# A change to a kernel

A Trainium2 kernel in raw Bass. Each change is traced through the code before it is run; then its result is given, and at the end why.

## The inputs

From the reference program:

~~~python
kernel_name = 'mk_decoder_preln_d1_seqx_r8_5bf762'
~~~

The reference program's inputs, by name, type and shape:

~~~text
x: float32 [32, 128, 128]
ctx_1024: float32 [32, 128, 128]
fside_Bx16xSxS2_0: float32 [32, 16, 128, 128]
fside_SxS2_0: float32 [128, 128]
mask_BxS2_bf0: bool [32, 128]
L0_attn_Wq: float32 [128, 128]
L0_attn_Wk: float32 [128, 128]
L0_attn_Wv: float32 [128, 128]
L0_attn_Wf: float32 [128, 256]
L0_attn_g_norm_w: float32 [32]
L0_attn_Wo: float32 [128, 128]
L0_xattn_Wq: float32 [128, 128]
L0_xattn_bq: float32 [128]
L0_xattn_Wk: float32 [128, 128]
L0_xattn_bk: float32 [128]
L0_xattn_Wv: float32 [128, 128]
L0_xattn_bv: float32 [128]
L0_xattn_Wo: float32 [128, 128]
L0_xattn_bo: float32 [128]
L0_ffn_wi: float32 [512, 128]
L0_ffn_bi: float32 [512]
L0_ffn_wo: float32 [128, 512]
L0_ffn_bo: float32 [128]
L0_ffn_lora_A: float32 [8, 16, 128]
L0_ffn_lora_B: float32 [8, 512, 16]
L0_ffn_gate_w: float32 [8, 128]
L0_ffn_gate_b: float32 [8]
~~~

## The kernel

This version passes the check below. Parts that the changes do not touch are left out, as marked.

~~~python
import concourse.bass as bass
from concourse import mybir
from contextlib import ExitStack
B, T, D = 32, 128, 128
GH, GK, GM = 4, 32, 64
XH, XD = 16, 8
XG = 4
NI = XH // XG
F, E, R = 512, 8, 16
FC = F // 128
PAIRS = B // 2
GROUP = 4
GROUPS = B // GROUP
# ... lines 14 to 16 left out
def need(engine, semaphore, count):
    if isinstance(count, int) and count <= 0:
        return
    engine.wait_ge(semaphore, count)
# ... lines 21 to 25 left out
def named(only):
    return lambda flag, name: flag and (only is None or name in only)
def upto(count, most):
    return min(count, most) if isinstance(count, int) else count
def decoder(nc, x, ctx_in, fside, amask, kmask, g_wq, g_wk, g_wv, g_wf, g_norm, g_wo,
# ... lines 31 to 35 left out
    with stack:
# ... lines 37 to 40 left out
        X = sb("X", [128, B, D])
# ... lines 42 to 75 left out
        kmask_sb = sb("kmask_sb", [128, B * 128], u8)
        la_raw = sb("la_raw", [128, 128])
        gw_raw = sb("gw_raw", [E, 128])
        woT = sb("woT", [128, FC, 128])
        laT = sb("laT", [128, 128])
        gwT = sb("gwT", [128, E])
        bi_col = sb("bi_col", [128, FC])
        neg_bi = sb("neg_bi", [128, FC])
# ... lines 84 to 87 left out
        before = sb("before", [128, E, E])
        P = sb("c_P", [128, 2, XH, 128])
        spare = P[:].rearrange("p q (n c) t -> p (q n) c t", c=FC)
# ... lines 91 to 93 left out
        NT = GROUP * 128
# ... lines 95 to 112 left out
        banks = stack.enter_context(nc.psum_tensor("banks", [128, 8, 512], fp32))
# ... lines 114 to 130 left out
        out_d = out.rearrange("b t d -> t b d")
        X_PARTS = ((0, 2), (2, 4), (4, 8), (8, 16), (16, 24), (24, 32))
        def bank(i):
            return banks[:, i, :]
        def x_part(sp, i):
            lo, hi = X_PARTS[i]
            sp.dma_start(X[:, lo:hi, :], x_d[:, lo:hi, :]).then_inc(s_x[i], 16)
        def setup_sync(sp):
            x_part(sp, 0)
            for src, lo in ((g_wq, 0), (g_wk, 128), (g_wf, 256)):
                sp.dma_start(g_wqkf[:, lo:lo + src.shape[1]], src).then_inc(s_gw, 16)
            sp.dma_start(g_wv_sb[:], g_wv).then_inc(s_gw, 16)
            x_part(sp, 1)
            sp.dma_start(wi_raw, wi.rearrange("(c p) d -> p c d", p=128)).then_inc(s_fw, 16)
            sp.dma_start(lb_in.rearrange("p c k -> p (c k)").rearrange("p (e n) -> p e n", e=E),
                         lora_b.rearrange("e (p c) r -> p e (c r)", c=FC)).then_inc(s_fw, 16)
            sp.dma_start(wo_raw, wo.rearrange("d (c f) -> d c f", c=FC)).then_inc(s_fw, 16)
            sp.dma_start(la_raw[:], lora_a.rearrange("e r d -> (e r) d")).then_inc(s_fw, 16)
            sp.dma_start(gw_raw[:], gate_w).then_inc(s_fw, 16)
            for c in range(FC):
                sp.dma_start(bi_col[:, c:c + 1], bi[c * 128:(c + 1) * 128, None]).then_inc(s_small, 16)
            sp.dma_start(fbo_row[:], bo[None, :]).then_inc(s_small, 16)
            sp.dma_start(gb_sb[:], gate_b[None, :].broadcast_to([128, E])).then_inc(s_small, 16)
            x_part(sp, 2)
            sp.dma_start(g_wo_raw[:], g_wo).then_inc(s_go, 16)
            for h in range(GH):
                sp.dma_start(g_norm_col[GK * h:GK * h + GK, :], g_norm[:, None]).then_inc(s_go, 16)
            for i in range(3, 6):
                x_part(sp, i)
            sp.dma_start(kmask_sb[:], kmask.rearrange("b s -> (b s)")[None, :].broadcast_to([128, B * 128])).then_inc(s_km, 16)
# ... lines 161 to 167 left out
        GW, GO, XW, FW, SMALL = 16 * 4, 16 * 5, 16 * 9, 16 * 5, 16 * (FC + 2)
# ... lines 169 to 201 left out
        def setup_lora(pool):
            pool.wait_ge(s_fw, FW)
            nc.gpsimd.tensor_copy(lb_raw.rearrange("p c (e r) -> p c e r", r=R),
                                  lb_in.rearrange("p c k -> p (c k)").rearrange("p (e c r) -> p c e r", e=E, c=FC)).then_inc(s_lb, 1)
# ... lines 206 to 218 left out
        def setup_tensor_1(pe):
            pe.wait_ge(s_fw, FW)
            turn_weights((bank(7)[:, 128 * c:128 * c + 128], wi_raw[:, c, :], ident[:]) for c in range(FC))
            turn_weights(((bank(3)[:, 0:128], la_raw[:], ident[:]), (bank(3)[:, 128:128 + E], gw_raw[:], ident[0:E, 0:E])))
            turn_weights((bank(5)[:, 128 * c:128 * c + 128], wo_raw[:, c, :], ident[:]) for c in range(FC))
            pe.wait_ge(s_lb, 1)
            places = bank(4).rearrange("k (p c) -> k c p", c=FC)
            turn_weights((places[:, c, :], lb_raw[:, c, :], ident[:]) for c in range(FC))
        def setup_tensor_2(pe):
# ... lines 228 to 233 left out
            for c in range(FC):
                nc.tensor.matmul(bank(6)[:, 128:256], bi_wide[:, c, :], woT[:, c, :], start=(c == 0), stop=False)
            nc.tensor.matmul(bank(6)[:, 128:256], twos[:], fbo_row[:], start=False, stop=True).then_inc(s_wT, 1)
        def setup_vector_0(dve):
# ... lines 238 to 243 left out
            nc.vector.tensor_copy(bi_wide, bi_col[:, :, None].broadcast_to([128, FC, 128])).then_inc(s_dconst, 1)
# ... lines 245 to 251 left out
        def setup_vector_1(dve):
            dve.wait_ge(s_wT, 4)
            nc.vector.tensor_copy(woT[:].rearrange("p i d -> p (i d)"), bank(5)).then_inc(s_wcopy, 1)
# ... lines 255 to 302 left out
        def inner(ap, n):
            return ap[:, :, None].broadcast_to([128, ap.shape[1], n])
        def gsa_tensor(pe, t, par, gate, turn, intra, mix, finish, ahead, only=None):
# ... lines 306 to 328 left out
            def values():
# ... lines 330 to 383 left out
            def outputs():
# ... lines 385 to 402 left out
            on = named(only)
            if on(intra, "attention"):
                attention()
            if on(mix, "turned"):
# ... lines 407 to 411 left out
            if on(intra, "logits"):
                slot_logits()
            if on(gate, "inputs"):
                x_turned()
            if on(mix, "mix"):
                slot_mix()
            if on(gate, "gates"):
                queries_keys_gates()
            if on(turn, "values"):
                values()
            if on(mix, "outputs"):
                outputs()
# ... lines 424 to 427 left out
        def gsa_normalise(act, p):
            need(act, G["neg"], p + 1)
            need(act, G["xTp"], p)
            for b in range(2):
                last = nc.scalar.activation(xn[:, b, :], X[:, 2 * p + b, :] if isinstance(p, int) else
                                            X[:, bass.ds(2 * p + b, 1), :].rearrange("p a d -> p (a d)"),
                                            ACT.Identity, bias=neg_mean[:, b:b + 1], scale=rstd[:, b:b + 1])
            last.then_inc(G["xn"], 1)
        def gsa_scalar(act, t, par, gate, turn, intra, mix, finish, ahead, only=None):
# ... lines 437 to 447 left out
            def logs():
                need(act, G["exp1"], t + 1)
                nc.scalar.activation(wk[:], wk[:], ACT.Ln, bias=1.0).then_inc(G["ln"], 1)
# ... lines 451 to 481 left out
            def outputs():
# ... lines 483 to 486 left out
            def root_logs():
# ... lines 488 to 490 left out
                nc.scalar.activation(rt[:], bank(2)[:, 0:256], ACT.Ln, bias=slot_eps[:, 0:1]).then_inc(G["rt"], 1)
            def roots():
# ... lines 493 to 496 left out
            on = named(only)
            if on(turn, "decays"):
                decays()
            if on(mix, "turned"):
                weights_turned()
            if on(finish, "roots"):
                root_logs()
            if on(turn, "gates"):
                sigmoids()
            if on(finish, "roots"):
                roots()
            if on(gate, "inputs"):
# ... lines 509 to 511 left out
            if on(ahead, "normalise"):
# ... lines 513 to 515 left out
            if on(gate, "gates"):
                absolutes()
            if on(gate, "gates"):
                exps()
            if on(gate, "gates"):
                logs()
            if on(mix, "outputs"):
                outputs()
# ... lines 524 to 533 left out
        def gsa_vector(dve, t, par, gate, turn, intra, mix, finish, ahead, only=None):
# ... lines 535 to 567 left out
            def slot_maxima():
# ... lines 569 to 574 left out
                nc.vector.tensor_tensor(lg[:], lgp, inner(mx[:], GM), ALU.subtract).then_inc(G["shift"], 1)
# ... lines 576 to 591 left out
            def values():
# ... lines 593 to 596 left out
            def add_to_stream():
                p = t - 4
                need(dve, G["y"], p + 1)
                x1 = X[:, bass.ds(2 * p, 2), :]
                nc.vector.tensor_tensor(x1, bank(3)[:, 0:256].rearrange("p (b d) -> p b d", b=2), x1, ALU.add).then_inc(G["x1"], 1)
            def statistics():
                gsa_stats(dve, t + 1)
            on = named(only)
            if on(intra, "attention"):
                causal_attention()
            if on(ahead, "statistics"):
                statistics()
            if on(turn, "silu"):
                silu()
            if on(intra, "logits"):
                slot_logits()
            if on(intra, "logits"):
# ... lines 614 to 616 left out
            if on(mix, "mix"):
                causal_mix()
            if on(intra, "sums"):
                slot_sums()
            if on(turn, "values"):
                values()
            if on(intra, "sums"):
                slot_sums_inverted()
            if on(finish, "stream"):
                add_to_stream()
            if on(gate, "gates"):
# ... lines 628 to 640 left out
        def gsa_pool(pool, t, par, gate, turn, intra, mix, finish, ahead, only=None):
# ... lines 642 to 664 left out
            def slot_weights():
# ... lines 666 to 669 left out
                nc.gpsimd.tensor_tensor(slots, slots, inner(ri[:], GM), ALU.mult).then_inc(G["pp"], 1)
            def roots_ahead():
                gsa_rstd(pool, t + 1)
            on = named(only)
            if on(ahead, "roots"):
                roots_ahead()
            if on(finish, "outputs"):
# ... lines 677 to 683 left out
            if on(mix, "squares"):
                squares()
        def gsa_peeled(tick, t, *only):
            tick(t, t % 2, *(0 <= t - k < PAIRS for k in (0, 1, 2, 3, 4, -1)), only or None)
        def gsa_loop(engine, tick):
            with engine.Fori(6, PAIRS - 2, 2) as t:
                tick(t, 0, True, True, True, True, True, True)
                tick(t + 1, 1, True, True, True, True, True, True)
# ... lines 692 to 709 left out
        C = {n: sem("c_" + n) for n in (
            "stats", "aggr", "vareps", "rstd", "xn", "Tp", "T", "qkp", "q", "k", "kbd", "cm", "fm",
            "sc", "tt", "ex", "ln", "rc", "pt", "ptD", "ptA", "pv", "oT", "vp", "yp", "v", "x2")}
# ... lines 713 to 718 left out
        def x_tensor(pe, m, q, norm, project, scores, attend, finish, only=None):
            n = 2 * m + q
            o = 1 - q
            def all_scores():
                need(pe, C["q"], n + 2)
                need(pe, C["kbd"], n + 2)
                need(pe, C["tt"], 4 * n + 4)
# ... lines 726 to 741 left out
            def values():
                need(pe, C["k"], min(n + 3, B) if isinstance(n, int) else n + 3)
                need(pe, C["q"], min(n + 3, B) if isinstance(n, int) else n + 3)
                nc.tensor.matmul(bank(0)[:, 128:256], xcT[:, o, 1, :], x_wT[:, 2, :], start=True, stop=True).then_inc(C["vp"], 1)
            def outputs():
# ... lines 747 to 770 left out
            on = named(only)
            if on(scores, "scores"):
                all_scores()
            if on(attend, "turned0"):
                weights_turned(0)
            if on(project, "inputs"):
                inputs_turned()
            if on(attend, "turned1"):
                weights_turned(1)
            if on(finish, "mix"):
# ... lines 781 to 783 left out
            if on(attend, "turned2"):
                weights_turned(2)
            if on(attend, "turned3"):
                weights_turned(3)
            if on(scores, "values"):
                values()
            if on(finish, "outputs"):
                outputs()
        def x_scalar(act, m, q, norm, project, scores, attend, finish, only=None):
            n = 2 * m + q
            o = 1 - q
            def exps(batch, par, i):
                need(act, C["tt"], 4 * batch + i + 1)
                for h in range(XG * i, XG * i + XG):
                    last = nc.scalar.activation(P[:, par, h, :], P[:, par, h, :], ACT.Exp, bias=mn[:, par, h:h + 1], scale=-1.0)
# ... lines 799 to 803 left out
            def queries():
                need(act, C["qkp"], n + 3)
                need(act, C["sc"], 4 * n + 4)
                nc.scalar.activation(qx[:, q, :], bank(0)[:, 0:128], ACT.Identity, bias=bq_col[:],
                                     scale=0.5 * float(XD) ** -0.5).then_inc(C["q"], 1)
            def keys():
                need(act, C["qkp"], n + 3)
                need(act, C["kbd"], n + 2)
                nc.scalar.activation(kx[:], bank(0)[:, 128:256], ACT.Identity, bias=bk_col[:]).then_inc(C["k"], 1)
# ... lines 813 to 824 left out
            on = named(only)
            if on(attend, "exps1"):
                exps(n, q, 1)
            if on(attend, "exps2"):
                exps(n, q, 2)
            if on(project, "inputs"):
                inputs_turned()
            if on(attend, "exps3"):
                exps(n, q, 3)
            if on(scores, "exps0"):
                exps(n + 1, o, 0)
            if on(finish, "sums"):
# ... lines 837 to 839 left out
            if on(finish, "sums"):
# ... lines 841 to 843 left out
            if on(attend, "turned3"):
                weights_turned()
        def x_row(m, q, k):
            n = 2 * m + q + k
            return X[:, n, :] if isinstance(n, int) else X[:, bass.ds(n, 1), :].rearrange("p a d -> p (a d)")
        def x_vector(dve, m, q, norm, project, scores, attend, finish, only=None):
            n = 2 * m + q
            o = 1 - q
            def score(i):
# ... lines 853 to 860 left out
                last.then_inc(C["tt"], 1)
            def statistics():
# ... lines 863 to 869 left out
            def normalise():
# ... lines 871 to 874 left out
            def masks():
                need(dve, C["fm"], n + 3)
                km = kmask_sb[:, bass.ds((n + 3) * T, T)]
                nc.vector.scalar_tensor_tensor(cm[:], km, -3.0e38, half_mask[:], ALU.mult, ALU.add).then_inc(C["cm"], 1)
            def outputs():
# ... lines 880 to 890 left out
            def values():
# ... lines 892 to 895 left out
            on = named(only)
            if on(norm, "statistics"):
                statistics()
            if on(scores, "scores0"):
                score(0)
            if on(attend, "turned0"):
                weights_turned(0)
            if on(scores, "scores1"):
                score(1)
            if on(attend, "turned1"):
                weights_turned(1)
            if on(scores, "scores2"):
                score(2)
            if on(norm, "aggregates"):
                aggregates()
            if on(scores, "scores3"):
                score(3)
            if on(finish, "outputs"):
                outputs()
            if on(attend, "turned2"):
                weights_turned(2)
            if on(finish, "stream"):
                add_to_stream()
            if on(scores, "values"):
                values()
            if on(norm, "normalise"):
                normalise()
            if on(norm, "masks"):
                masks()
        def x_pool(pool, m, q, norm, project, scores, attend, finish, only=None):
            n = 2 * m + q
            def roots():
# ... lines 928 to 933 left out
            def biases():
                need(pool, C["cm"], n + 3)
                need(pool, s_fs[q], 32 * (m + 2))
                need(pool, C["tt"], 4 * n + 4)
                nc.gpsimd.tensor_tensor(fm[:, q, :, :], fs[:, q, :, :], bc(cm[:], XH), ALU.add).then_inc(C["fm"], 1)
            def keys_apart():
                need(pool, C["k"], n + 3)
                need(pool, C["sc"], 4 * n + 4)
                nc.gpsimd.tensor_tensor(kbd[:, q, :, :], bc(kx[:], XG), inner(k_mask[:], 128), ALU.mult).then_inc(C["kbd"], 1)
            on = named(only)
# ... lines 944 to 947 left out
            if on(norm, "roots"):
                roots()
        def x_peeled(step, n, *only):
            step(n // 2, n % 2, *(0 <= n + k < B for k in (3, 2, 1, 0, -1)), only or None)
        def x_loop(engine, step):
            for n in range(4, B - 4):
                x_peeled(step, n)
        def x_loads(sp):
            def load(m, q):
                n = 2 * m + q
                need(sp, C["Tp"], n - 1)
                sp.dma_start(ctxb[:, q, :], ctx_in[bass.ds(n, 1)].rearrange("o s d -> (o s) d")).then_inc(s_ctx[q], 16)
                need(sp, C["fm"], n - 1)
                bias = fside[bass.ds(n, 1)].rearrange("o h t s -> (o t) h s")
                for half in range(2):
                    rows = slice(64 * half, 64 * half + 64)
                    sp.dma_start(fs[rows, q, :, :], bias[rows, :, :]).then_inc(s_fs[q], 16)
            load(0, 0)
            load(0, 1)
            with sp.Fori(1, B // 2, 1) as m:
# ... lines 968 to 975 left out
        ex = carve([128, GROUP, E])
        beats = carve([128, GROUP, E, E])
        ties = carve([128, GROUP, E, E])
        rank = carve([128, GROUP * E])
        top = carve([128, GROUP * E])
        den = carve([128, GROUP])
        rden = carve([128, GROUP])
        num = carve([128, GROUP])
        vs = carve([128, 2, GROUP])
        hot = carve([128, 2, GROUP, E * R])
        r1 = carve([128, FC, NT])
        hT = carve([128, FC, NT])
        us = carve([128, 2, NT]).bitcast(fp32r)
        y3 = carve([128, 2, GROUP, 128])
        gated_bias = carve([128, GROUP, 128])
        assert at[0] <= late
        M = {n: sem("f_" + n) for n in (
            "stats", "aggr", "vareps", "rstd", "xn", "Tp", "xT", "lg", "up", "uT", "l0", "mx", "sh", "ex", "fl", "gt", "eq",
            "eq2", "sum", "rank", "top", "et", "num", "den", "rden", "vs", "hot1", "hot", "hp", "um", "i1", "r1", "i2", "h",
# ... lines 995 to 1001 stand in the diff
                need(pe, M["uT"], t)
                for b in range(GROUP):
                    last = nc.tensor.transpose(bank(1)[:, 128 * b:128 * b + 128], xn3[:, b, :], ident[:])
                last.then_inc(M["Tp"], 1)
            def logits():
                need(pe, M["xT"], t + 1)
                need(pe, M["l0"], t)
                for b in range(GROUP):
                    last = nc.tensor.matmul(bank(4)[:, E * b:E * b + E], xT3[:, q, 128 * b:128 * b + 128], gwT[:],
                                            start=True, stop=True)
                last.then_inc(M["lg"], 1)
            def lora_inner():
                need(pe, M["xT"], t + 1)
                nc.tensor.matmul(bank(1), laT[:], xT3[:, q, :], start=True, stop=True).then_inc(M["up"], 1)
            def choices_turned():
                need(pe, M["hot"], t + 1)
                need(pe, M["um"], t)
                for w in range(2):
                    for b in range(GROUP):
                        last = nc.tensor.transpose(bank(5 + w)[:, 128 * b:128 * b + 128], hot[:, w, b, :], ident[:])
                last.then_inc(M["hp"], 1)
            def product(out, weight, moving, start, stop, **also):
                for k, (a, b) in enumerate(PASSES):
                    last = nc.tensor.matmul(out, weight[:, a, :], moving[:, b, :], start=start and k == 0,
                                            stop=stop and k == len(PASSES) - 1, **also)
                return last
            p, o = t - 1, 1 - q
            def first(c):
                need(pe, M["x_low"], p + 1)
                need(pe, M["h"], FC * p + c - 1)
                product(bank(2 + c % 2), wi_s[:, :, 128 * c:128 * c + 128], xs[:, o, :, :], True, False)
                need(pe, M["um"], p + 1)
                product(bank(2 + c % 2), lb_s[:, :, 128 * c:128 * c + 128], um[:, o, 0, :, :], False, True).then_inc(M["i1"], 1)
            def second(c):
# ... lines 1036 to 1041 stand in the diff
                for b in range(GROUP):
                    for c in range(FC):
# ... lines 1044 to 1071 stand in the diff
                need(act, M["i1"], FC * p + c + 1)
                need(act, M["h"], FC * (p - 1) + c + 1)
                nc.scalar.activation(r1[:, c, :], bank(2 + c % 2), ACT.Relu, bias=bi_col[:, c:c + 1]).then_inc(M["r1"], 1)
            def x_turned():
                need(act, M["Tp"], t + 1)
                need(act, M["x_low"], t - 1)
                nc.scalar.copy(xT3[:, q, :], bank(1)).then_inc(M["xT"], 1)
            def x_high():
                need(act, M["xT"], t + 1)
                need(act, M["i1"], FC * (t - 1))
                nc.scalar.copy(xs[:, q, HIGH, :], xT3[:, q, :]).then_inc(M["x_high"], 1)
            def lora_inner():
                need(act, M["up"], t + 1)
                need(act, M["u_low"], t)
                nc.scalar.copy(uT[:], bank(1)).then_inc(M["uT"], 1)
                need(act, M["uT"], t + 1)
                need(act, M["um"], t)
                nc.scalar.copy(us[:, HIGH, :], uT[:]).then_inc(M["u_high"], 1)
            def gate_exps():
# ... lines 1091 to 1111 stand in the diff
                g = t + k
                return X[:, GROUP * g:GROUP * g + GROUP, :] if isinstance(g, int) else X[:, bass.ds(GROUP * g, GROUP), :]
            def step(ins, name):
                ins.then_inc(M[name], 1)
                need(dve, M[name], t + 1)
            def statistics():
                need(dve, M["aggr"], GROUP * (t + 1))
                src = x3(1)
                for b in range(GROUP):
                    nc.vector.bn_stats(stats[:, b, :], src[:, b, :]).then_inc(M["stats"], 1)
                need(dve, M["vareps"], t + 1)
                hold(dve, M["stats"], GROUP * (t + 2), s_passed)
                for b in range(GROUP):
                    nc.vector.bn_aggr(meanvar[:, b, :], stats[:, b, :]).then_inc(M["aggr"], 1)
            def normalise():
                need(dve, M["rstd"], t + 2)
                need(dve, M["Tp"], t + 1)
                src = x3(1)
                for b in range(GROUP):
                    last = nc.vector.tensor_scalar(xn3[:, b, :], src[:, b, :], meanvar[:, b, 0:1], rstd[:, b:b + 1],
                                                   ALU.subtract, ALU.mult)
                last.then_inc(M["xn"], 1)
            def logits():
# ... lines 1135 to 1138 left out
                step(nc.vector.tensor_tensor(lgt[:], lgt[:], inner(rmx[:], E), ALU.subtract), "sh")
            def ranks():
# ... lines 1141 to 1152 left out
            def choices():
                need(dve, M["rank"], t + 1)
                need(dve, M["hp"], t)
                wide = inner(rank[:], R)
                h0 = hot[:, 0, :, :].rearrange("p b (e r) -> p (b e) r", r=R)
                h1 = hot[:, 1, :, :].rearrange("p b (e r) -> p (b e) r", r=R)
                step(nc.vector.tensor_scalar(h0, wide, 0.0, None, ALU.is_equal), "hot1")
                nc.vector.scalar_tensor_tensor(h1, wide, 1.0, h0, ALU.is_equal, ALU.subtract).then_inc(M["hot"], 1)
            def gates():
# ... lines 1162 to 1166 left out
                need(dve, M["num"], t + 1)
                need(dve, M["out"], t - 1)
                need(dve, M["bias"], t - 1)
                nc.vector.tensor_tensor(vs[:, q, :], num[:], rden[:], ALU.mult).then_inc(M["vs"], 1)
            def chosen_inner():
                need(dve, M["hp"], t + 1)
                need(dve, M["u_low"], t + 1)
                need(dve, M["i2"], FC * (t - 1))
                for w in range(2):
                    for part in (HIGH, LOW):
                        last = nc.vector.tensor_tensor(um[:, q, w, part, :], bank(5 + w), us[:, part, :], ALU.mult)
                last.then_inc(M["um"], 1)
            def hidden(c):
                need(dve, M["i2"], FC * p + c + 1)
                need(dve, M["y"], p)
                nc.vector.scalar_tensor_tensor(hT[:, c, :], bank(2 + c % 2), neg_bi[:, c:c + 1], r1[:, c, :],
                                               ALU.max, ALU.add).then_inc(M["h"], 1)
            def add_to_stream():
                old = x3(-1)
                need(dve, M["y"], p + 1)
# ... lines 1187 to 1219 stand in the diff
                need(pool, M["rstd"], t + 1)
                nc.gpsimd.tensor_tensor(vareps[:], meanvar[:, :, 1], eps_tile[:, 0:GROUP], ALU.add).then_inc(M["vareps"], 1)
                need(pool, M["vareps"], t + 2)
                need(pool, M["xn"], t + 1)
                nc.gpsimd.tensor_tensor(rstd[:], vareps[:], minus_half[:, 0:GROUP], ALU.pow).then_inc(M["rstd"], 1)
            def x_low():
                need(pool, M["x_high"], t + 1)
                nc.gpsimd.tensor_tensor(xs[:, q, LOW, :], xT3[:, q, :], xs[:, q, HIGH, :], ALU.subtract).then_inc(M["x_low"], 1)
            def u_low():
                need(pool, M["u_high"], t + 1)
                nc.gpsimd.tensor_tensor(us[:, LOW, :], uT[:], us[:, HIGH, :], ALU.subtract).then_inc(M["u_low"], 1)
            def output_bias():
                need(pool, M["vs"], t + 1)
                need(pool, M["added"], t)
                nc.gpsimd.tensor_tensor(gated_bias[:], bc(f_bias[:], GROUP), inner(vs[:, q, :], 128), ALU.mult).then_inc(M["bias"], 1)
# ... lines 1235 to 1249 stand in the diff
                tick(m, 1, True, True, True)
# ... lines 1251 to 1263 stand in the diff
            setup_sync(sp)
            x_loads(sp)
            f_stores(sp)
        @blk.gpsimd
        def _(pool):
            gsa = lambda *a: gsa_pool(pool, *a)
            cross = lambda *a: x_pool(pool, *a)
            experts = lambda *a: f_pool(pool, *a)
            setup_identity(pool)
            gsa_rstd(pool, 0)
            setup_slot_masks(pool)
            gsa_peeled(gsa, 0)
            setup_lora(pool)
            setup_constants(pool)
            for t in range(1, 6):
                gsa_peeled(gsa, t)
            gsa_loop(pool, gsa)
            for t in range(PAIRS - 2, PAIRS):
                gsa_peeled(gsa, t)
            pool.wait_ge(G["xn"], PAIRS)
            x_peeled(cross, -3)
            gsa_peeled(gsa, PAIRS)
            pool.wait_ge(s_xw, XW)
            pool.wait_ge(s_wcopy, 6)
            pool.wait_ge(s_dconst, 5)
            x_peeled(cross, -2)
            gsa_peeled(gsa, PAIRS + 1, "outputs")
            gsa_peeled(gsa, PAIRS + 1, "weights")
            x_peeled(cross, -1)
            gsa_peeled(gsa, PAIRS + 1, "squares")
            x_peeled(cross, 0)
            gsa_peeled(gsa, PAIRS + 2, "outputs", "squares")
            x_peeled(cross, 1)
            gsa_peeled(gsa, PAIRS + 3)
            for n in range(2, 4):
                x_peeled(cross, n)
            x_loop(pool, cross)
            for n in range(B - 4, B - 2):
                x_peeled(cross, n)
# ... lines 1303 to 1312 stand in the diff
                f_peeled(experts, t)
        @blk.scalar
        def _(act):
            gsa = lambda *a: gsa_scalar(act, *a)
            cross = lambda *a: x_scalar(act, *a)
            experts = lambda *a: f_scalar(act, *a)
            setup_loads(act)
            nc.scalar.preload_act_table_set("natural_log_exp_and_others")
            gsa_normalise(act, 0)
            for t in range(0, 2):
                gsa_peeled(gsa, t)
            act.wait_ge(s_const, 1)
            for t in range(2, 6):
                gsa_peeled(gsa, t)
            gsa_loop(act, gsa)
            for t in range(PAIRS - 2, PAIRS + 1):
                gsa_peeled(gsa, t)
            act.wait_ge(s_dconst, 5)
            act.wait_ge(s_xw, XW)
            gsa_peeled(gsa, PAIRS + 1, "turned", "roots")
            x_peeled(cross, -2)
            gsa_peeled(gsa, PAIRS + 1, "exps")
            x_peeled(cross, -1, "inputs", "keys", "queries")
            gsa_peeled(gsa, PAIRS + 2, "turned")
            gsa_peeled(gsa, PAIRS + 1, "outputs")
            x_peeled(cross, -1, "exps0")
            x_peeled(cross, 0, "exps1", "exps2")
            gsa_peeled(gsa, PAIRS + 2, "outputs")
            x_peeled(cross, 0, "exps3", "inputs", "keys", "queries", "exps0", "turned3")
            gsa_peeled(gsa, PAIRS + 2, "roots")
            x_peeled(cross, 1)
            gsa_peeled(gsa, PAIRS + 3)
            for n in range(2, 4):
                x_peeled(cross, n)
            x_loop(act, cross)
            for n in range(B - 4, B - 2):
                x_peeled(cross, n)
# ... lines 1350 to 1363 stand in the diff
        @blk.vector
        def _(dve):
            gsa = lambda *a: gsa_vector(dve, *a)
            cross = lambda *a: x_vector(dve, *a)
            experts = lambda *a: f_vector(dve, *a)
            dve.wait_ge(s_x[0], 16)
            gsa_stats(dve, 0)
            dve.wait_ge(s_x[1], 16)
            gsa(0, 0, False, False, False, False, False, True)
            setup_vector_0(dve)
            gsa(0, 0, True, False, False, False, False, False)
            dve.wait_ge(s_masks, 1)
            dve.wait_ge(s_x[2], 16)
            gsa(1, 1, False, True, False, False, False, True)
            setup_vector_1(dve)
            gsa(1, 1, True, False, False, False, False, False)
            setup_vector_2(dve)
            gsa_peeled(gsa, 2)
            dve.wait_ge(s_x[3], 16)
            gsa_peeled(gsa, 3)
# ... lines 1384 to 1392 left out
            x_peeled(cross, -3, "statistics", "aggregates")
            gsa_peeled(gsa, PAIRS)
            dve.wait_ge(s_km, 16)
            x_peeled(cross, -3, "normalise", "masks")
            gsa_peeled(gsa, PAIRS + 1, "attention")
            x_peeled(cross, -2, "statistics", "aggregates")
            gsa_peeled(gsa, PAIRS + 1, "logits")
            x_peeled(cross, -2, "normalise", "masks")
            gsa_peeled(gsa, PAIRS + 1, "sums")
            gsa_peeled(gsa, PAIRS + 1, "mix")
            x_peeled(cross, -1, "statistics", "aggregates", "scores0", "scores1", "scores2", "scores3")
            gsa_peeled(gsa, PAIRS + 2, "mix")
            gsa_peeled(gsa, PAIRS + 1, "stream")
            x_peeled(cross, -1, "values", "normalise", "masks")
            x_peeled(cross, 0)
            x_peeled(cross, 1)
            gsa_peeled(gsa, PAIRS + 2, "stream")
            x_peeled(cross, 2)
            gsa_peeled(gsa, PAIRS + 3)
            dve.wait_ge(G["x1"], PAIRS)
            x_peeled(cross, 3)
            x_loop(dve, cross)
            for n in range(B - 4, B - 2):
# ... lines 1416 to 1432 stand in the diff
        @blk.tensor
        def _(pe):
            gsa = lambda *a: gsa_tensor(pe, *a)
            cross = lambda *a: x_tensor(pe, *a)
            experts = lambda *a: f_tensor(pe, *a)
            pe.wait_ge(s_ident, 1)
            pe.wait_ge(s_gw, GW)
            gsa_peeled(gsa, 0)
            setup_tensor_0(pe)
            setup_tensor_1(pe)
            pe.wait_ge(s_masks, 1)
            pe.wait_ge(s_wcopy, 3)
            gsa_peeled(gsa, 1)
            setup_tensor_2(pe)
            pe.wait_ge(s_wcopy, 5)
            pe.wait_ge(s_dconst, 5)
            gsa_peeled(gsa, 2)
            pe.wait_ge(s_wcopy, 6)
            for t in range(3, 6):
                gsa_peeled(gsa, t)
# ... lines 1453 to 1458 left out
            gsa_peeled(gsa, PAIRS + 1, "logits", "mix")
            pe.wait_ge(G["shift"], PAIRS)
            pe.wait_ge(G["rt"], PAIRS - 2)
            x_peeled(cross, -1, "scores", "inputs", "queries")
            gsa_peeled(gsa, PAIRS + 2, "turned")
            gsa_peeled(gsa, PAIRS + 1, "outputs")
            x_peeled(cross, -1, "values")
            gsa_peeled(gsa, PAIRS + 2, "mix")
            gsa_peeled(gsa, PAIRS + 1, "project")
            gsa_peeled(gsa, PAIRS + 2, "outputs")
            pe.wait_ge(G["un"], PAIRS)
            x_peeled(cross, 0, "scores", "inputs", "turned0")
            pe.wait_ge(G["x1"], PAIRS - 2)
            x_peeled(cross, 0, "turned1", "queries", "turned2", "turned3", "values")
            pe.wait_ge(C["ptD"], 3)
            gsa_peeled(gsa, PAIRS + 2, "squares")
            x_peeled(cross, 1, "scores")
            pe.wait_ge(G["rt"], PAIRS - 1)
            x_peeled(cross, 1, "turned0", "inputs", "turned1", "mix", "queries", "turned2", "turned3", "values", "outputs")
            pe.wait_ge(C["ptD"], 6)
            gsa_peeled(gsa, PAIRS + 3, "squares")
            pe.wait_ge(C["ptA"], 2)
            gsa_peeled(gsa, PAIRS + 2, "project")
            x_peeled(cross, 2, "scores")
            pe.wait_ge(G["rt"], PAIRS)
            x_peeled(cross, 2, "turned0", "inputs")
            pe.wait_ge(G["x1"], PAIRS - 1)
            x_peeled(cross, 2, "turned1", "mix", "queries", "turned2", "turned3", "values", "outputs")
            pe.wait_ge(C["ptA"], 3)
            gsa_peeled(gsa, PAIRS + 3, "project")
            x_peeled(cross, 3, "scores", "turned0", "inputs")
            pe.wait_ge(G["x1"], PAIRS)
            x_peeled(cross, 3, "turned1", "mix", "queries", "turned2", "turned3", "values", "outputs")
# ... lines 1492 to 1508 stand in the diff
_INS = ['x', 'ctx_1024', 'fside_Bx16xSxS2_0', 'fside_SxS2_0', 'mask_BxS2_bf0', 'L0_attn_Wq', 'L0_attn_Wk', 'L0_attn_Wv',
        'L0_attn_Wf', 'L0_attn_g_norm_w', 'L0_attn_Wo', 'L0_xattn_Wq', 'L0_xattn_bq', 'L0_xattn_Wk', 'L0_xattn_bk',
        'L0_xattn_Wv', 'L0_xattn_bv', 'L0_xattn_Wo', 'L0_xattn_bo', 'L0_ffn_wi', 'L0_ffn_bi', 'L0_ffn_wo', 'L0_ffn_bo',
        'L0_ffn_lora_A', 'L0_ffn_lora_B', 'L0_ffn_gate_w', 'L0_ffn_gate_b']
def kernel(**inputs):
    import numpy as _np
    import concourse.bacc as _bacc
    from concourse import mybir as _mybir
    from concourse.bass_utils import run_bass_kernel_spmd as _run
    nc = _bacc.Bacc("TRN2", target_bir_lowering=False, num_devices=1)
    arrays, args = {}, []
    for name in _INS:
        a = _np.ascontiguousarray(inputs[name])
        arrays[f"in_{name}_dram"] = a
        args.append(nc.dram_tensor(f"in_{name}_dram", a.shape, _mybir.dt.from_np(a.dtype), kind="ExternalInput").ap())
    out = nc.dram_tensor("out_dram", (B, T, D), _mybir.dt.float32, kind="ExternalOutput").ap()
    decoder(nc, *args, out)
    r = _run(nc, [arrays], core_ids=[0])
    return r.results[0]["out_dram"]
~~~

## The check

Each version is built for the chip and then run in the instruction-level simulator with its race detector on. The run must end, and the outputs must be finite and agree with the reference within bounds. A version can fail by a data race, a semaphore race, a deadlock, NaN or inf, wrong values, a read of memory that it has not written, or a refusal by the build. The simulator fills memory that was never written with NaN and refuses most reads of bytes that still belong to an earlier tile.

## Change 1, to the kernel above

~~~diff
--- before.py
+++ after.py
@@ -995,7 +995,7 @@
             "y", "out", "bias", "added",
             "x_high", "x_low", "u_high", "u_low")}
         s_out = [sem(f"stored{i}") for i in range(2)]
-        def f_tensor(pe, m, q, norm, route, expert, parts=(0, 1, 2, 3)):
+        def f_tensor(pe, m, q, norm, route, expert, only=None):
             t = 2 * m + q
             def x_turned():
                 need(pe, M["xn"], t + 1)
@@ -1036,6 +1036,14 @@
                 need(pe, M["r1"], FC * p + c + 1)
                 product(bank(2 + c % 2), lb_s[:, :, 128 * c:128 * c + 128], um[:, o, 1, :, :], False, True,
                         skip_group_check=True).then_inc(M["i2"], 1)
+            def down_part(c):
+                need(pe, M["h"], FC * p + c + 1)
+                need(pe, M["out"], p)
+                for b in range(GROUP):
+                    last = nc.tensor.matmul(bank(7)[:, 128 * b:128 * b + 128], hT[:, c, 128 * b:128 * b + 128],
+                                            woT[:, c, :], start=(c == 0), stop=(c == FC - 1), skip_group_check=True)
+                    if c == FC - 1:
+                        last.then_inc(M["y"], 1)
             def down():
                 need(pe, M["h"], FC * p + FC)
                 need(pe, M["out"], p)
@@ -1044,28 +1052,42 @@
                         last = nc.tensor.matmul(bank(7)[:, 128 * b:128 * b + 128], hT[:, c, 128 * b:128 * b + 128],
                                                 woT[:, c, :], start=(c == 0), stop=(c == FC - 1))
                 last.then_inc(M["y"], 1)
-            if route and 0 in parts:
+            if expert and not route:
+                first(0)
+                first(1)
+                second(0)
+                second(1)
+                first(2)
+                first(3)
+                down_part(0)
+                second(2)
+                second(3)
+                for c in range(1, FC):
+                    down_part(c)
+                return
+            on = named(only)
+            if on(route, "inputs"):
                 x_turned()
-            if expert:
+            if on(expert, "first"):
                 first(0)
-            if route and 1 in parts:
+            if on(route, "logits"):
                 logits()
-            if expert:
+            if on(expert, "experts"):
                 second(0)
                 first(1)
-            if route and 1 in parts:
+            if on(route, "logits"):
                 lora_inner()
-            if expert:
+            if on(expert, "experts"):
                 second(1)
                 first(2)
                 first(3)
                 second(2)
                 second(3)
-            if route and 2 in parts:
+            if on(route, "choices"):
                 choices_turned()
-            if expert:
+            if on(expert, "down"):
                 down()
-        def f_scalar(act, m, q, norm, route, expert, parts=(0, 1, 2, 3)):
+        def f_scalar(act, m, q, norm, route, expert, only=None):
             t = 2 * m + q
             p = t - 1
             def relu(c):
@@ -1091,21 +1113,22 @@
                 need(act, M["sh"], t + 1)
                 need(act, M["den"], t)
                 nc.scalar.activation(ex[:], lgt[:], ACT.Exp).then_inc(M["ex"], 1)
-            if route and 0 in parts:
+            on = named(only)
+            if on(route, "inputs"):
                 x_turned()
-            if expert:
+            if on(expert, "first"):
                 relu(0)
-            if route and 1 in parts:
+            if on(route, "logits"):
                 gate_exps()
-            if expert:
+            if on(expert, "experts"):
                 relu(1)
-            if route and 1 in parts:
+            if on(route, "logits"):
                 lora_inner()
                 x_high()
-            if expert:
+            if on(expert, "experts"):
                 relu(2)
                 relu(3)
-        def f_vector(dve, m, q, norm, route, expert, parts=(0, 1, 2, 3)):
+        def f_vector(dve, m, q, norm, route, expert, only=None):
             t = 2 * m + q
             p, o = t - 1, 1 - q
             def x3(k):
@@ -1187,33 +1210,39 @@
                 need(dve, M["added"], p + 1)
                 need(dve, s_out[o], 16 * (m + q))
                 for b in range(GROUP):
+                    if not route:
+                        need(dve, M["y"], p + 1 + b)
                     last = nc.vector.scalar_tensor_tensor(y3[:, o, b, :], bank(7)[:, 128 * b:128 * b + 128], vs[:, o, b:b + 1],
                                                           old[:, b, :], ALU.mult, ALU.add)
-                last.then_inc(M["out"], 1)
-            if norm and 0 in parts:
+                    if not route:
+                        last.then_inc(M["out"], 1)
+                if route:
+                    last.then_inc(M["out"], 1)
+            on = named(only)
+            if on(norm, "statistics"):
                 statistics()
-            if route and 1 in parts:
+            if on(route, "logits"):
                 logits()
-            if expert:
+            if on(expert, "experts"):
                 hidden(0)
-            if route and 1 in parts:
+            if on(route, "ranks"):
                 ranks()
-            if expert:
+            if on(expert, "experts"):
                 hidden(1)
-            if route and 1 in parts:
+            if on(route, "choices"):
                 choices()
-            if route and 2 in parts:
+            if on(route, "gates"):
                 gates()
-            if expert:
+            if on(expert, "experts"):
                 hidden(2)
                 hidden(3)
-            if route and 2 in parts:
+            if on(route, "inner"):
                 chosen_inner()
-            if norm and 3 in parts:
+            if on(norm, "normalise"):
                 normalise()
-            if expert:
+            if on(expert, "experts"):
                 add_to_stream()
-        def f_pool(pool, m, q, norm, route, expert, parts=(0, 1, 2, 3)):
+        def f_pool(pool, m, q, norm, route, expert, only=None):
             t = 2 * m + q
             def roots():
                 need(pool, M["aggr"], GROUP * (t + 2))
@@ -1235,15 +1264,17 @@
                 need(pool, M["bias"], t + 1)
                 x3 = X[:, bass.ds(GROUP * t, GROUP), :]
                 nc.gpsimd.tensor_tensor(x3, x3, gated_bias[:], ALU.add).then_inc(M["added"], 1)
-            if route and 1 in parts:
+            on = named(only)
+            if on(route, "inputs"):
                 x_low()
-            if norm and 0 in parts:
+            if on(norm, "roots"):
                 roots()
-            if route and 2 in parts:
+            if on(route, "inner"):
                 u_low()
+            if on(route, "bias"):
                 output_bias()
-        def f_peeled(tick, t, parts=(0, 1, 2, 3)):
-            tick(t // 2, t % 2, *(0 <= t + k < GROUPS for k in (1, 0, -1)), parts)
+        def f_peeled(tick, t, *names):
+            tick(t // 2, t % 2, *(0 <= t + k < GROUPS for k in (1, 0, -1)), names or None)
         def f_loop(engine, tick):
             with engine.Fori(1, GROUPS // 2 - 1, 1) as m:
                 tick(m, 0, True, True, True)
@@ -1251,13 +1282,14 @@
         def f_stores(sp):
             for q in range(2):
                 sp.sem_inc(s_out[q], 16)
-            with sp.Fori(0, GROUPS // 2, 1) as m:
-                for q in range(2):
-                    g = 2 * m + q
-                    sp.wait_ge(M["out"], g + 1)
-                    sp.dma_start(out_d[:, bass.ds(GROUP * g, GROUP), :], y3[:, q, :, :]).then_inc(s_out[q], 16)
-            for q in range(2):
-                sp.wait_ge(s_out[q], 16 * (GROUPS // 2 + 1))
+            for g in range(GROUPS - 1):
+                sp.wait_ge(M["out"], g + 1)
+                sp.dma_start(out_d[:, GROUP * g:GROUP * g + GROUP, :], y3[:, g % 2, :, :]).then_inc(s_out[g % 2], 16)
+            for b in range(GROUP):
+                sp.wait_ge(M["out"], GROUPS + b)
+                sp.dma_start(out_d[:, GROUP * (GROUPS - 1) + b, :], y3[:, 1, b, :]).then_inc(s_out[1], 16)
+            sp.wait_ge(s_out[0], 16 * (GROUPS // 2 + 1))
+            sp.wait_ge(s_out[1], 16 * (GROUPS // 2 + GROUP))
         blk = stack.enter_context(nc.Block())
         @blk.sync
         def _(sp):
@@ -1303,10 +1335,11 @@
             pool.wait_ge(C["xn"], B)
             f_peeled(experts, -1)
             x_peeled(cross, B - 2)
-            f_peeled(experts, 0, (0,))
-            f_peeled(experts, 0, (1,))
-            f_peeled(experts, 0, (2, 3))
-            x_peeled(cross, B)
+            pool.wait_ge(M["hot"], 1)
+            f_peeled(experts, 0, "inner")
+            f_peeled(experts, 0, "roots")
+            f_peeled(experts, 0, "inputs")
+            f_peeled(experts, 0, "bias")
             f_peeled(experts, 1)
             f_loop(pool, experts)
             for t in range(GROUPS - 2, GROUPS + 1):
@@ -1350,14 +1383,16 @@
             act.wait_ge(s_small, SMALL)
             act.wait_ge(G["x1"], PAIRS)
             f_peeled(experts, -1)
-            x_peeled(cross, B - 2)
-            f_peeled(experts, 0, (0,))
+            x_peeled(cross, B - 2, "exps1", "exps2", "exps3", "exps0", "sums")
             x_peeled(cross, B - 1, "exps1")
-            f_peeled(experts, 0, (1,))
-            x_peeled(cross, B - 1, "exps2", "exps3", "sums", "turned3")
-            f_peeled(experts, 0, (2, 3))
+            x_peeled(cross, B - 2, "turned3")
+            f_peeled(experts, 0, "inputs")
+            x_peeled(cross, B - 1, "exps2")
+            f_peeled(experts, 0, "logits")
+            x_peeled(cross, B - 1, "exps3", "sums", "turned3")
             x_peeled(cross, B)
-            f_peeled(experts, 1)
+            f_peeled(experts, 1, "first")
+            f_peeled(experts, 1, "inputs", "logits", "experts")
             f_loop(act, experts)
             for t in range(GROUPS - 2, GROUPS + 1):
                 f_peeled(experts, t)
@@ -1416,17 +1451,23 @@
                 x_peeled(cross, n)
             dve.wait_ge(C["xn"], B)
             dve.wait_ge(C["x2"], 2 * GROUP)
-            f_peeled(experts, -1)
-            x_peeled(cross, B - 2)
-            f_peeled(experts, 0, (0,))
+            f_peeled(experts, -1, "statistics")
+            x_peeled(cross, B - 2, "scores0", "turned0", "scores1", "turned1")
+            f_peeled(experts, -1, "normalise")
+            x_peeled(cross, B - 2, "scores2", "scores3", "outputs", "turned2", "values")
+            f_peeled(experts, 0, "logits")
+            x_peeled(cross, B - 2, "stream")
             x_peeled(cross, B - 1, "turned0")
-            f_peeled(experts, 0, (1,))
+            f_peeled(experts, 0, "ranks", "choices")
             x_peeled(cross, B - 1, "turned1", "outputs", "turned2", "stream")
-            f_peeled(experts, 0, (3,))
-            f_peeled(experts, 0, (2,))
-            x_peeled(cross, B)
+            f_peeled(experts, 0, "statistics")
+            f_peeled(experts, 0, "inner", "normalise")
+            x_peeled(cross, B, "outputs")
+            f_peeled(experts, 0, "gates")
+            f_peeled(experts, 1, "statistics")
+            x_peeled(cross, B, "stream")
             dve.wait_ge(C["x2"], B)
-            f_peeled(experts, 1)
+            f_peeled(experts, 1, "logits", "experts", "ranks", "choices", "gates", "inner", "normalise")
             f_loop(dve, experts)
             for t in range(GROUPS - 2, GROUPS + 1):
                 f_peeled(experts, t)
@@ -1492,17 +1533,24 @@
             x_loop(pe, cross)
             for n in range(B - 4, B - 2):
                 x_peeled(cross, n)
-            f_peeled(experts, -1)
-            x_peeled(cross, B - 2)
+            x_peeled(cross, B - 2, "scores", "turned0", "turned1", "mix", "turned2", "turned3", "values")
+            pe.wait_ge(C["tt"], 4 * B - 2)
+            f_peeled(experts, 0, "inputs")
+            x_peeled(cross, B - 1, "turned0")
+            x_peeled(cross, B - 2, "outputs")
+            f_peeled(experts, 0, "logits")
+            x_peeled(cross, B - 1, "turned1", "mix", "turned2")
             pe.wait_ge(C["tt"], 4 * B)
-            f_peeled(experts, 0, (0,))
-            x_peeled(cross, B - 1, "turned0")
-            f_peeled(experts, 0, (1,))
-            x_peeled(cross, B - 1, "turned1", "mix", "turned2", "turned3", "outputs")
-            f_peeled(experts, 0, (2,))
-            x_peeled(cross, B)
+            f_peeled(experts, 0, "choices")
+            x_peeled(cross, B - 1, "outputs")
+            x_peeled(cross, B - 1, "turned3")
+            x_peeled(cross, B, "mix")
+            f_peeled(experts, 1, "first")
+            f_peeled(experts, 1, "inputs")
+            x_peeled(cross, B, "outputs")
+            f_peeled(experts, 1, "logits", "experts", "choices")
             pe.wait_ge(C["x2"], B)
-            f_peeled(experts, 1)
+            f_peeled(experts, 1, "down")
             f_loop(pe, experts)
             for t in range(GROUPS - 2, GROUPS + 1):
                 f_peeled(experts, t)
~~~

### Trace

1. The diff, hunk by hunk.
   - `f_tensor` takes `only` instead of `parts`.
   - New `down_part(c)`: four matmuls into the column blocks of `bank(7)`, with `start=(c == 0)`, `skip_group_check=True`, and `y` incremented per `b` at `c == 3`.
   - New last-tick order on the tensor engine when `expert and not route`: banks 2, 3, 7; semaphores `i1`, `i2`, `h`, `r1`, `y`.
   - Named parts replace numbers in `f_tensor`, `f_scalar`, `f_vector`, `f_pool` and `f_peeled`.
   - `add_to_stream`: in the last tick, a `y` wait and an `out` increment per `b`.
   - `f_stores`: unrolled, the last group stored in four DMAs; `out`, `s_out`.
   - Pool, scalar, vector and tensor transition: cross ticks B-2, B-1, B interleaved with expert ticks -1, 0, 1; the `tt` wait becomes 4B-2 before expert "inputs" (bank 1).

2. Store counts. GROUPS is 8. The last expert tick has t=8, m=4, q=0, p=7, o=1. `out` goes from 7 to 8, 9, 10, 11, one per `b`, and the stores wait for `GROUPS + b`, the same numbers. `need(dve, s_out[o], 16 * (m + q))` asks for 64. The initial 16 plus stores g=1, 3, 5 gives 64, so it is met. The final waits are 80 on `s_out[0]` (16 + 4·16) and 128 on `s_out[1]` (16 + 3·16 + 4·16). Both match exactly. The last stores read `y3[:, 1, b, :]`, and `o` is 1. No mismatch.

3. Does the last-tick tensor order deadlock? `first(0)` and `first(1)` need `h` of 27 and 28, both from tick 7. `second(0)` needs `r1` 29, from `relu(0)`, which needs `i1` 29 from `first(0)`. `second(1)` is alike. `first(2)` needs `h` 29, from `hidden(0)` after `i2` 29. `first(3)` needs `h` 30, from `hidden(1)` after `second(1)`. `down_part(0)` needs `h` 29 and `out` 7. `second(2)` and `second(3)` follow `relu(2)` and `relu(3)`. Banks 2 and 3 alternate, and each rewrite waits for its reader through `h`. This part is live and ordered.

4. Transition, vector and tensor side. Tensor "inputs" of tick 0 needs `xn` 1. On the vector queue `normalise` of tick -1 follows scores1 and turned1 of B-2. It needs `rstd` 1, which the Pool gives in `f_peeled(experts, -1)` from the earlier vector "statistics". The tensor queue issues turned0 and turned1 earlier. `tt` 126 comes from `score(1)` of batch 31. The scores-bank allocation and `weights_turned` are left out, so whether 126 frees bank 1 cannot be settled here.

5. Transition, later waits. Vector "logits" of tick 0 needs `lg`; tensor "logits" needs `xT` 1 from scalar "inputs". Scalar "logits" starts with `gate_exps`, which needs `sh` from vector "logits". `hot` 1 then comes from vector "choices", without a tensor dependency in its printed waits (`hp` 0). Tensor "choices" needs `hot` 1. Pool "inner" needs `u_high` from scalar `lora_inner`. Pool "roots" of tick 0 needs `aggr` 8, from vector "statistics", placed before "inner". Vector `chosen_inner` needs `hp` 1 and `u_low` 1, and `normalise` needs `rstd` 2. All are produced earlier on their queues. Tensor `first(0)` of tick 1 needs `x_low` 1 and `um` 1: Pool "inputs" and vector "inner". Pool "bias" needs `vs` from "gates", which follows vector x(B, "outputs"), behind tensor x(B, "mix"), itself queued before `first(0)`. No cycle in the printed waits.

6. Tick 1 order. Scalar does `relu(0)`, then `x_turned`; tensor does `first(0)`, then inputs, then the remainder: the same order. Vector "statistics" of tick 1 needs `aggr` 8 and `vareps` 2, both from tick 0. "down" waits for `C["x2"]` 32, and the vector queue passes "stream" of B before the remainder of tick 1. Closed on the printed lines.

7. `down_part` and the written bits. Does each of four column blocks keep its partial? The order in `down_part(0)` is b=0..3, each with `start=True` in the same `bank(7)` on all 128 partitions. The Trainium skill's PSUM page states that a `first_mm` matmul clears the bits of the whole 2 KiB bank on the quadrants it writes. So b=1's start clears b=0's bits, and b=3's start leaves bits set only on columns 384 to 511. `down_part(1)` with `start=False` then overwrites blocks 0, 1 and 2 and adds only in block 3. The c=0 product is lost for three batches of the last group. `down` in the earlier code finished c=0..3 of one block before the next block's start, so it did not meet this. `skip_group_check=True` removes only a check, not the clearing. This gives finite wrong values in batches 28, 29 and 30, seen when outputs are compared.

8. Per-block `y`. Is a vector read of `bank(7)` concurrent with a tensor write of it? In `down_part(3)`, b=0's matmul increments `y` to 8. The tensor queue goes on at once to b=1, 2, 3, with no wait between. The vector engine has `need(dve, M["y"], p + 1 + b)`, hence 8 for b=0, and then reads `bank(7)[:, 0:128]` on all 128 partitions. At that time matmul b=1 writes `bank(7)[:, 128:256]`, also on all partitions. Nothing orders that read after b=1, 2 or 3; the other waits, `added` and `s_out`, concern other memory.

9. Could the columns being disjoint excuse it? The Trainium skill's PSUM page says that two different engines on one bank and quadrant collide even at disjoint columns, reads included, and that the guard must be by bank and quadrant. The kernel elsewhere follows that: cross `values()` waits for `C["q"]`, whose reader takes `bank(0)[:, 0:128]`, although it writes only columns 128 to 256. The earlier `down` raised `y` once, after its last matmul, which kept bank 7 quiet during the vector reads. That protection is gone in the last tick. Three matmuls remain after the first signal, so the overlap window is real.

10. Weighing. The printed counts and waits close for stores, queues and the last tick. Two faults sit in `down_part`. The bank-7 read against the still-running writes is met during the run. The lost c=0 partials are certain too, but show only in the comparison at the end. The forecast is a PSUM bank conflict on bank 7 between the vector engine and the tensor engine, with wrong values as the next most likely outcome if that conflict is not reported.

Verdict before the run: it fails with a data race (chance of passing: 9 in 100).

### Result

The version failed with a data race.

~~~text
PsumBankConflict: PSUM bank conflict (core 0): DVE READ(banks) and the earlier PE WRITE(banks) both use PSUM bank 7, partitions 0-31, and nothing orders them: the earlier instruction is PE instruction #3233 and engine DVE is only synchronized with PE instructions through #3230.
Prior Instruction I-10040 :  PE Matmult out=[dt.float32@banks_set+3968:[[4096, 128], [1, 128]]] in=[dt.float32@woT_set+384:[[512, 128], [1, 128]], dt.float32@shared_set+7704:[[18432, 128], [1, 128]]] start_tensor_calc=False stop_tensor_calc=True tile_size=(128, 128) tile_position=(0, 0)  update:S[f_y]++1
Current Instruction I-6047 : DVE TensorScalarPtr wait:S[f_y]>=8 out=[dt.float32@shared_set+9368:[[18432, 128], [1, 128]]] in=[dt.float32@banks_set+3584:[[4096, 128], [1, 128]], dt.float32@shared_set+2708:[[18432, 128], [1, 1]], dt.float32@X_set+3584:[[4096, 128], [1, 128]]] op0=AluOpType.mult reverse0=False op1=AluOpType.add reverse1=False apply_transpose=False is_tensor_scalar_addr=False is_scalar_tensor_tensor=True is_tensor_tensor_scan=False negate_second_output=False  update:S[f_out]++1
~~~

## Trying a fix

Step 8: I-6047 waits for `f_y` 8 and reads bank 7 at 3584 (b=0), synchronized through PE #3230; I-10040, #3233, writes 3968 (b=3). Separate banks 4 to 7 keep the per-block signals and also cure step 7's cleared partials; one late signal would leave those.

~~~diff
--- before.py
+++ after.py
@@ -1041,5 +1041,5 @@
                 need(pe, M["out"], p)
                 for b in range(GROUP):
-                    last = nc.tensor.matmul(bank(7)[:, 128 * b:128 * b + 128], hT[:, c, 128 * b:128 * b + 128],
+                    last = nc.tensor.matmul(bank(4 + b)[:, 0:128], hT[:, c, 128 * b:128 * b + 128],
                                             woT[:, c, :], start=(c == 0), stop=(c == FC - 1), skip_group_check=True)
                     if c == FC - 1:
@@ -1213,5 +1213,6 @@
                     if not route:
                         need(dve, M["y"], p + 1 + b)
-                    last = nc.vector.scalar_tensor_tensor(y3[:, o, b, :], bank(7)[:, 128 * b:128 * b + 128], vs[:, o, b:b + 1],
+                    down = bank(7)[:, 128 * b:128 * b + 128] if route else bank(4 + b)[:, 0:128]
+                    last = nc.vector.scalar_tensor_tensor(y3[:, o, b, :], down, vs[:, o, b:b + 1],
                                                           old[:, b, :], ALU.mult, ALU.add)
                     if not route:
~~~

Each block now has its own bank, so its final signal precedes the only read, and each `start` clears only its own bits. Banks 4, 5 and 6 are idle with `route` false; the wait for `out` 7 follows tick 7's vector reads of them, likely including the left-out logits read. The `y` and `out` counts are unchanged. The remaining risk is a hidden fault in the final stores or wrong values from the reordered transition; a pass is likely. Chance of passing: 88 in 100.

The patched version passed the check.

The run confirms that the patched version passes in the simulator; it was not run on a chip. The patch cures the conflict while keeping the signal and store per block. By the code, giving each block its own bank also ends the clearing that step 7 found, though no run tested that alone. It gives up no printed overlap.

## Why change 1 failed

The deciding rule is on the Trainium skill's PSUM page: two engines conflict per bank and quadrant, even at disjoint columns. Before the change, `down` raised `y` once, after its last matmul, and that protected the reads.

A chip could be harmed wherever the read and one of the remaining writes overlap in time, since that page reports error 1004 and wrong data as measured for such overlaps.

The trace in hindsight. Step 8 decided it, with step 9 supplying the bank-and-quadrant rule; both hold. The stores recount to `out` 8 to 11 and final waits 80 and 128.

Step 7's second fault, lost c = 0 partials for batches 28 to 30, follows from the PSUM page but was not shown by a run, since the conflict stopped the failing version before its outputs were compared. The patched version lacks it, because each block has a bank to itself.

Step 4 left open whether `tt` 126 frees bank 1, and step 5's `lg` wait lies in left-out lines. The failing run does not settle them separately; the patched version keeps that transition and passes, in the simulator only.

To carry over. When one completion signal after a group of matmuls is split into a signal per block, check whether the blocks share a PSUM bank and quadrant: a reader on another engine, released by an early block, can collide with the later writes even in other columns, unless something else orders them. If accumulation is also interleaved across the blocks, check that one block's `start` does not clear another's written bits.
